# Tanh recurrence with compensated early steps, then a quantised gated feed-forward

A Trainium2 kernel in raw Bass, and a series of changes to it. Each change is traced through the code, then its result is given.

The kernel runs 32 recurrent tanh steps and then a quantised gated feed-forward block with a residual add. In the first 11 steps each of 128 links is a rank-one product: the tensor engine forms a grid-rounded part, which the scalar engine copies to `p1` and Pool sums into the eight-slot ring `H`, and then the remainder, which the vector engine folds through `low`, `r` and the carry `A`. After every eight links an amount in `shift` moves from `A` into the ring, and after 128 links the vector engine evaluates tanh in 135 waited operations. The other 21 steps use plain matmuls and the scalar engine's `Tanh`, followed by scale, round and matmul stages. Counting semaphores, in the first 11 steps with thresholds in `t`, `i`, `half`, `m`, `g` and `u`, order the engines; an initial `CREDIT` of eight links lets the first pass through each ring go ahead.

## The inputs

The reference program's inputs, by name, type and shape:

~~~text
x: float32 [128, 32, 128]
cond_1024: float32 [128, 128]
L0_cond_Wx: float32 [128, 128]
L0_cond_Wh: float32 [128, 128]
L0_cond_b: float32 [128]
L0_ffn_w_gate: float32 [384, 128]
L0_ffn_w_up: float32 [384, 128]
L0_ffn_w_down: float32 [128, 384]
~~~

## The kernel

This version passes the check below.

~~~python
from contextlib import ExitStack
import concourse.bass as bass
from concourse import mybir
F32 = mybir.dt.float32
F32R = mybir.dt.float32r
ALU = mybir.AluOpType
ACT = mybir.ActivationFunctionType
AX = mybir.AxisListType
P = 128
EXACT = 11
GRID = 2.0 ** -19
GRID_BIAS = 1.5 * 2.0 ** 23 * GRID
COND_SCALE = 8.0
Q4 = 4
RING = 8
TANH_CLAMP = 7.99881172180175781
TANH_SMALL = 0.0004
TANH_NUM = [-2.76076847742355e-16, 2.00018790482477e-13, -8.60467152213735e-11,
            5.12229709037114e-08, 1.48572235717979e-05, 6.37261928875436e-04,
            4.89352455891786e-03]
TANH_DEN = [1.19825839466702e-06, 1.18534705686654e-04, 2.26843463243900e-03,
            4.89352518554385e-03]
ROUND_BIAS = 1.5 * 2.0 ** 23
SETUP_ZEROED = 8
SETUP_DONE = SETUP_ZEROED + 4 + 2 * 7 + 2 * 7 + 2
TAIL_OPS = 9 + 6 * 17 + 24
def exact_steps(nc, x_sb, hsT, ident, x, cond, Wx, Wh, b):
    with ExitStack() as ctx:
        def sb(name, shape, dt=F32):
            return ctx.enter_context(nc.sbuf_tensor(name, shape, dt))
        def psum(name, shape):
            return ctx.enter_context(nc.psum_tensor(name, shape, F32))
        def sem(name):
            return ctx.enter_context(nc.semaphore(name))
        products = [psum(f"products{i}", [P, 2, Q4, P]) for i in range(2)]
        split_T = psum("split_T", [P, 2, 4, P])
        state_T = psum("state_T", [P, 512])
        moving = [sb(f"moving{c}", [P, 4, 32, P], F32R) for c in range(2)]
        st_all = [sb(f"st_all{c}", [P, 4, P], F32R) for c in range(2)]
        st_hh = [sb(f"st_hh{c}", [P, 4, P], F32R) for c in range(2)]
        st_ll = [sb(f"st_ll{c}", [P, 4, P], F32R) for c in range(2)]
        st_hl = [sb(f"st_hl{c}", [P, 4, P], F32R) for c in range(2)]
        bias_in = sb("bias_in", [P, P], F32R)
        bias_out = sb("bias_out", [P, P], F32R)
        ones = sb("ones", [P, 1, P], F32R)
        x_now = sb("x_now", [P, 4, 2, 64], F32R)
        h_split = sb("h_split", [P, 4, 2, 64], F32R)
        p1 = [sb(f"p1_{i}", [P, 2, Q4, P]) for i in range(2)]
        H = sb("H", [P, RING, 2, P])
        H_moved = sb("H_moved", [P, 2, P])
        A = sb("A", [P, 2, P])
        low = sb("low", [P, 2, P])
        r = sb("r", [P, 2, P])
        shift = [sb(f"shift{i}", [P, 2, P]) for i in range(2)]
        h_now = sb("h_now", [P, P])
        b_rows = sb("b_rows", [P, P])
        hscale = sb("hscale", [P, 1])
        spare = [EXACT + 1]
        def in_spare(shape):
            slots = 1
            for n in shape[1:-1]:
                slots *= n
            v = hsT[:, spare[0]:spare[0] + slots, :]
            spare[0] += slots
            assert spare[0] <= hsT.shape[1]
            if len(shape) == 2:
                return v.rearrange("p a n -> p (a n)")
            if len(shape) == 5:
                return v.rearrange("p (a b c) n -> p a b c n", a=shape[1], b=shape[2])
            return v
        z, zc, sq, small1 = (in_spare([P, P]) for _ in range(4))
        poly, prod, rsum, back = (in_spare([P, 2, P]) for _ in range(4))
        cross = in_spare([P, 2, 2, 2, P])
        sq_split = H[:, 1, :, :].bitcast(F32R)
        poly_split = H[:, 2:4, :, :].bitcast(F32R)
        coef = sb("coef", [P, 7, 2])
        small = sb("small", [P, P])
        w_piece = [H[:, 2 * c:2 * c + 2, :, :].bitcast(F32R).rearrange("p a b h -> p (a b) h") for c in range(2)]
        mask = sb("mask", [P, 32])
        x_in, cond_in, w_in, b_in = sem("x_in"), sem("cond_in"), sem("w_in"), sem("b_in")
        mask_ready = sem("mask_ready")
        setup_done = sem("setup_done")
        act_setup = sem("act_setup")
        split_ready = sem("split_ready")
        x_high = sem("x_high")
        x_low = sem("x_low")
        transposed = sem("transposed")
        stationary_ready = sem("stationary_ready")
        state_stored = sem("state_stored")
        p1_ready = sem("p1_ready")
        p1_copied = sem("p1_copied")
        p2_ready = sem("p2_ready")
        grid_sum = sem("grid_sum")
        moved = sem("moved")
        low_done = sem("low_done")
        rounded = sem("rounded")
        carried = sem("carried")
        shift_made = sem("shift_made")
        shifted = sem("shifted")
        tanh_op = sem("tanh_op")
        LINKS = P
        BLOCKS = LINKS // RING
        QUADS = LINKS // Q4
        CREDIT = RING
        SHIFTS = BLOCKS + 3
        block = ctx.enter_context(nc.Block())
        @block.sync
        def _(sp):
            sp.dma_start(x_sb[:, :, :], x).then_inc(x_in, 16)
            sp.dma_start(h_now[:, :], cond).then_inc(cond_in, 16)
            for c, W in enumerate((Wx, Wh)):
                for q in range(4):
                    sp.dma_start(p1[c][32 * q:32 * q + 32, 0, :, :],
                                 W.rearrange("(g j) h -> j g h", j=32)).then_inc(w_in, 16)
            sp.dma_start(b_rows[:, :], b.partition_broadcast(P)).then_inc(b_in, 16)
        @block.gpsimd
        def _(pool):
            nc.gpsimd.memset(mask[:, :], 0.0).then_inc(mask_ready, 1)
            nc.gpsimd.memset(ident[:, :], 0.0).then_inc(mask_ready, 1)
            pool.wait_ge(mask_ready, 2)
            for q in range(4):
                nc.gpsimd.affine_select(out=mask[32 * q:32 * q + 32, :], in_=mask[32 * q:32 * q + 32, :],
                                        compare_op=ALU.not_equal, fill=1.0, base=0, pattern=[[-1, 32]],
                                        channel_multiplier=1).then_inc(mask_ready, 1)
                pool.wait_ge(mask_ready, q + 3)
            nc.gpsimd.affine_select(out=ident[:, :], in_=ident[:, :], compare_op=ALU.not_equal, fill=1.0,
                                    base=0, pattern=[[-1, P]], channel_multiplier=1).then_inc(mask_ready, 1)
            pool.wait_ge(x_in, 16)
            pool.wait_ge(setup_done, SETUP_DONE)
            with pool.Fori(0, EXACT) as t:
                pool.wait_ge(x_high, t + 1)
                nc.gpsimd.tensor_tensor(x_now[:, :, :, 32:64], x_sb[:, bass.ds(t, 1), :]
                                        .rearrange("p t (g j) -> p g t j", j=32).broadcast_to([P, 4, 2, 32]),
                                        x_now[:, :, :, 0:32].bitcast(F32), ALU.subtract).then_inc(x_low, 1)
                pool.wait_ge(carried, CREDIT + t * LINKS)
                pool.wait_ge(shift_made, t * SHIFTS + 3)
                nc.gpsimd.tensor_tensor(H[:, RING - 1, :, :], shift[0][:, :, :], shift[0][:, :, :],
                                        ALU.add).then_inc(moved, 1)
                with pool.Fori(0, BLOCKS // 2) as i:
                    for half in range(2):
                        pool.wait_ge(shift_made, t * SHIFTS + i * 2 + (half + 3))
                        pool.wait_ge(moved, t * (BLOCKS + 1) + i * 2 + (half + 1))
                        pool.wait_ge(grid_sum, CREDIT + t * LINKS + i * (2 * RING) + half * RING)
                        nc.gpsimd.tensor_tensor(H_moved[:, :, :], H[:, RING - 1, :, :], shift[1 - half][:, :, :],
                                                ALU.add).then_inc(moved, 1)
                        for m in range(RING):
                            k = i * (2 * RING) + (half * RING + m)
                            if m % Q4 == 0:
                                pool.wait_ge(p1_copied, t * QUADS + i * 4 + (2 * half + m // Q4 + 1))
                            pool.wait_ge(carried, t * LINKS + k + 1)
                            if m == 0:
                                pool.wait_ge(moved, t * (BLOCKS + 1) + i * 2 + (half + 2))
                            else:
                                pool.wait_ge(grid_sum, CREDIT + t * LINKS + k)
                            nc.gpsimd.tensor_tensor(
                                H[:, m, :, :], H_moved[:, :, :] if m == 0 else H[:, m - 1, :, :],
                                p1[m // Q4][:, :, m % Q4, :], ALU.add).then_inc(grid_sum, 1)
        @block.scalar
        def _(act):
            act.wait_ge(x_in, 16)
            act.wait_ge(setup_done, SETUP_DONE)
            with act.Fori(0, EXACT) as t:
                nc.scalar.copy(x_now[:, :, :, 0:32], x_sb[:, bass.ds(t, 1), :]
                               .rearrange("p t (g j) -> p g t j", j=32).broadcast_to([P, 4, 2, 32])).then_inc(x_high, 1)
                act.wait_ge(transposed, t + 1)
                for c in range(2):
                    nc.scalar.copy(st_all[c][:, :, :], split_T[:, c, :, :])
                    nc.scalar.mul(st_hh[c][0:32, :, :], split_T[0:32, c, :, :], -1.0)
                    nc.scalar.mul(st_ll[c][32:64, :, :], split_T[32:64, c, :, :], -1.0)
                    nc.scalar.mul(st_hl[c][64:128, :, :], split_T[64:128, c, :, :], -1.0) \
                        .then_inc(stationary_ready, 1)
                nc.scalar.copy(hsT[:, bass.ds(t, 1), :], state_T[:, 0:P].rearrange("p (a n) -> p a n", a=1)) \
                    .then_inc(state_stored, 1)
                with act.Fori(0, BLOCKS) as i:
                    for u in range(2):
                        act.wait_ge(p1_ready, t * QUADS + i * 2 + (u + 1))
                        act.wait_ge(grid_sum, t * LINKS + i * RING + (u * Q4 + Q4))
                        nc.scalar.copy(p1[u][:, :, :, :], products[u][:, :, :, :]).then_inc(p1_copied, 1)
            act.wait_ge(transposed, EXACT + 1)
            nc.scalar.copy(hsT[:, EXACT, :], state_T[:, 0:P]).then_inc(state_stored, 1)
        @block.tensor
        def _(pe):
            ones_quad = ones[:, :, :].broadcast_to([P, Q4, P])
            def transpose_state():
                nc.tensor.transpose(state_T[:, 0:P], h_now[:, :], ident[:, :]).then_inc(transposed, 1)
            pe.wait_ge(mask_ready, 7)
            pe.wait_ge(setup_done, SETUP_DONE)
            with pe.Fori(0, EXACT) as t:
                pe.wait_ge(split_ready, t + 1)
                pe.wait_ge(x_low, t + 1)
                for c, split in ((0, x_now), (1, h_split)):
                    for g in range(4):
                        nc.tensor.transpose(split_T[:, c, g, :],
                                            split[:, g, :, :].bitcast(F32).rearrange("p a b -> p (a b)"),
                                            ident[:, :])
                transpose_state()
                for g in range(4):
                    with pe.Fori(0, 4) as i:
                        pe.wait_ge(stationary_ready, t * 2 + 2)
                        for u in range(2):
                            pe.wait_ge(low_done, t * LINKS + i * RING + (g * 32 + u * Q4 + Q4))
                            for c in range(2):
                                out = products[u][:, c, :, :]
                                rhs = moving[c][:, g, bass.ds(i * RING + u * Q4, Q4), :]
                                nc.tensor.matmul(out, bias_in[:, :], ones_quad, start=True, stop=False)
                                nc.tensor.matmul(out, st_all[c][:, g, :], rhs, start=False, stop=False)
                                last = nc.tensor.matmul(out, bias_out[:, :], ones_quad, start=False, stop=True)
                            last.then_inc(p1_ready, 1)
                            pe.wait_ge(p1_copied, t * QUADS + i * 2 + (g * 8 + u + 1))
                            for c in range(2):
                                out = products[u][:, c, :, :]
                                rhs = moving[c][:, g, bass.ds(i * RING + u * Q4, Q4), :]
                                for st in (st_hh, st_hl, st_ll):
                                    last = nc.tensor.matmul(out, st[c][:, g, :], rhs, start=False,
                                                            stop=(st is st_ll), skip_group_check=True)
                            last.then_inc(p2_ready, 1)
            pe.wait_ge(split_ready, EXACT + 1)
            pe.wait_ge(state_stored, EXACT)
            transpose_state()
        @block.vector
        def _(dve):
            n_setup = [0]
            def setup(ins):
                n_setup[0] += 1
                ins.then_inc(setup_done, 1)
                dve.wait_ge(setup_done, n_setup[0])
            def f(ap):
                return ap.bitcast(F32)
            for c in range(2):
                for st in (st_hh, st_hl, st_ll):
                    setup(nc.vector.memset(f(st[c][:, :, :]), 0.0))
            setup(nc.vector.memset(f(bias_in[:, :]), 0.0))
            setup(nc.vector.memset(f(bias_out[:, :]), 0.0))
            assert n_setup[0] == SETUP_ZEROED
            setup(nc.vector.memset(f(bias_in[0:1, :]), GRID_BIAS))
            setup(nc.vector.memset(f(bias_out[0:1, :]), -GRID_BIAS))
            setup(nc.vector.memset(f(ones[:, :, :]), 1.0))
            setup(nc.vector.memset(hscale[:, :], COND_SCALE))
            for j, (a, bb) in enumerate(zip(TANH_NUM, [1.0, 1.0, 1.0] + TANH_DEN)):
                setup(nc.vector.memset(coef[:, j, 0:1], a))
                setup(nc.vector.memset(coef[:, j, 1:2], bb))
            dve.wait_ge(w_in, 16 * 8)
            dve.wait_ge(mask_ready, 7)
            for c in range(2):
                w = p1[c][:, 0, :, :]
                setup(nc.vector.tensor_copy(w_piece[c][:, :, :], w))
                for q in (1, 2):
                    s = slice(32 * q, 32 * q + 32)
                    setup(nc.vector.tensor_tensor(w_piece[c][s, :, :], w[s, :, :],
                                                  f(w_piece[c][s, :, :]), ALU.subtract))
                for g in range(4):
                    setup(nc.vector.tensor_tensor(
                        moving[c][:, g, :, :],
                        f(w_piece[c][:, g, :]).rearrange("p (a h) -> p a h", a=1).broadcast_to([P, 32, P]),
                        mask[:, :].rearrange("p (k a) -> p k a", a=1).broadcast_to([P, 32, P]), ALU.mult))
            dve.wait_ge(cond_in, 16)
            setup(nc.vector.tensor_scalar(h_now[:, :], h_now[:, :], 1.0 / COND_SCALE, None, ALU.mult))
            n_op = [0]
            now = [None]
            def op(ins):
                n_op[0] += 1
                ins.then_inc(tanh_op, 1)
                dve.wait_ge(tanh_op, now[0] * TAIL_OPS + n_op[0] if now[0] is not None else n_op[0])
            hv = h_now[:, :].rearrange("p (g a j) -> p g a j", a=1, j=32).broadcast_to([P, 4, 2, 32])
            h_hi, h_lo = h_split[:, :, :, 0:32], h_split[:, :, :, 32:64]
            setup(nc.vector.tensor_copy(h_hi, hv))
            nc.vector.tensor_tensor(h_lo, hv, f(h_hi), ALU.subtract) \
                .then_inc(split_ready, 1)
            assert n_setup[0] == SETUP_DONE
            nc.vector.memset(A[:, :, :], 0.0).then_inc(carried, CREDIT)
            nc.vector.memset(low[:, :, :], 0.0).then_inc(low_done, CREDIT)
            nc.vector.memset(r[:, :, :], 0.0).then_inc(grid_sum, CREDIT)
            dve.wait_ge(b_in, 16)
            with dve.Fori(0, EXACT) as t:
                now[0] = t
                n_op[0] = 0
                dve.wait_ge(carried, CREDIT + t * LINKS)
                dve.wait_ge(low_done, CREDIT + t * LINKS)
                nc.vector.memset(A[:, :, :], 0.0).then_inc(shift_made, 1)
                nc.vector.memset(shift[0][:, :, :], 0.0).then_inc(shift_made, 1)
                nc.vector.memset(shift[1][:, :, :], 0.0).then_inc(shift_made, 1)
                with dve.Fori(0, BLOCKS // 2) as i:
                    for half in range(2):
                        dve.wait_ge(shift_made, t * SHIFTS + i * 2 + (half + 3))
                        dve.wait_ge(carried, CREDIT + t * LINKS + i * (2 * RING) + half * RING)
                        nc.vector.tensor_tensor(A[:, :, :], A[:, :, :], shift[1 - half][:, :, :],
                                                ALU.subtract).then_inc(shifted, 1)
                        dve.wait_ge(shifted, t * BLOCKS + i * 2 + (half + 1))
                        for m in range(RING):
                            k = i * (2 * RING) + (half * RING + m)
                            if m % Q4 == 0:
                                dve.wait_ge(p2_ready, t * QUADS + i * 4 + (2 * half + m // Q4 + 1))
                            if m:
                                dve.wait_ge(carried, CREDIT + t * LINKS + k)
                            if m == Q4:
                                nc.vector.tensor_scalar(shift[half][:, :, :], A[:, :, :], GRID_BIAS, -GRID_BIAS,
                                                        ALU.add, ALU.add).then_inc(shift_made, 1)
                            nc.vector.tensor_tensor(low[:, :, :], A[:, :, :], products[m // Q4][:, :, m % Q4, :],
                                                    ALU.subtract).then_inc(low_done, 1)
                            dve.wait_ge(grid_sum, CREDIT + t * LINKS + k + 1)
                            dve.wait_ge(low_done, CREDIT + t * LINKS + k + 1)
                            nc.vector.tensor_tensor(r[:, :, :], H[:, m, :, :], low[:, :, :],
                                                    ALU.add).then_inc(rounded, 1)
                            dve.wait_ge(rounded, t * LINKS + k + 1)
                            nc.vector.tensor_tensor(A[:, :, :], r[:, :, :], H[:, m, :, :],
                                                    ALU.subtract).then_inc(carried, 1)
                dve.wait_ge(shift_made, t * SHIFTS + SHIFTS)
                op(nc.vector.tensor_tensor(zc[:, :], r[:, 0, :], b_rows[:, :], ALU.add))
                op(nc.vector.scalar_tensor_tensor(out=z[:, :], in0=r[:, 1, :], scalar=hscale[:, 0:1],
                                                  in1=zc[:, :], op0=ALU.mult, op1=ALU.add))
                op(nc.vector.memset(hscale[:, :], 1.0))
                op(nc.vector.tensor_scalar(zc[:, :], z[:, :], -TANH_CLAMP, TANH_CLAMP, ALU.max, ALU.min))
                op(nc.vector.tensor_tensor(sq[:, :], zc[:, :], zc[:, :], ALU.mult))
                def split(dst_hi, dst_lo, src):
                    op(nc.vector.tensor_copy(dst_hi, src))
                    op(nc.vector.tensor_tensor(dst_lo, src, f(dst_hi), ALU.subtract))
                split(sq_split[:, 0, :], sq_split[:, 1, :], sq[:, :])
                op(nc.vector.memset(poly[:, 0, :], TANH_NUM[0]))
                op(nc.vector.memset(poly[:, 1, :], TANH_DEN[0]))
                sq_b = sq[:, :].rearrange("p (a n) -> p a n", a=1)
                for j in range(1, 7):
                    lanes = 1 if j < 4 else 2
                    shape = [P, lanes, P]
                    v = poly[:, 0:lanes, :]
                    add = coef[:, j, 0:lanes].rearrange("p (a b) -> p a b", b=1).broadcast_to(shape)
                    split(poly_split[:, 0, 0:lanes, :], poly_split[:, 1, 0:lanes, :], v)
                    op(nc.vector.tensor_tensor(prod[:, 0:lanes, :], sq_b.broadcast_to(shape), v, ALU.mult))
                    op(nc.vector.tensor_tensor(rsum[:, 0:lanes, :], prod[:, 0:lanes, :], add, ALU.add))
                    op(nc.vector.tensor_tensor(back[:, 0:lanes, :], rsum[:, 0:lanes, :], add, ALU.subtract))
                    for s in range(2):
                        sp_ = f(sq_split[:, s, :]).rearrange("p (a n) -> p a n", a=1).broadcast_to(shape)
                        for u in range(2):
                            op(nc.vector.tensor_tensor(cross[:, s, u, 0:lanes, :], sp_,
                                                       f(poly_split[:, u, 0:lanes, :]), ALU.mult))
                    rest = cross[:, 0, 0, 0:lanes, :]
                    op(nc.vector.tensor_tensor(rest, rest, back[:, 0:lanes, :], ALU.subtract))
                    for s, u in ((0, 1), (1, 0), (1, 1)):
                        op(nc.vector.tensor_tensor(rest, rest, cross[:, s, u, 0:lanes, :], ALU.add))
                    op(nc.vector.tensor_tensor(back[:, 0:lanes, :], rsum[:, 0:lanes, :],
                                               back[:, 0:lanes, :], ALU.subtract))
                    op(nc.vector.tensor_tensor(back[:, 0:lanes, :], add, back[:, 0:lanes, :], ALU.subtract))
                    op(nc.vector.tensor_tensor(rest, rest, back[:, 0:lanes, :], ALU.add))
                    op(nc.vector.tensor_tensor(v, rsum[:, 0:lanes, :], rest, ALU.add))
                num, den, rcp, q0, rem = poly[:, 0, :], poly[:, 1, :], prod[:, 0, :], prod[:, 1, :], back[:, 0, :]
                op(nc.vector.tensor_tensor(num, zc[:, :], num, ALU.mult))
                op(nc.vector.reciprocal(rcp, den))
                op(nc.vector.tensor_tensor(q0, num, rcp, ALU.mult))
                split(poly_split[:, 0, 0, :], poly_split[:, 1, 0, :], q0)
                split(poly_split[:, 0, 1, :], poly_split[:, 1, 1, :], den)
                first = True
                for s in range(2):
                    for u in range(2):
                        op(nc.vector.tensor_tensor(back[:, 1, :], f(poly_split[:, s, 0, :]),
                                                   f(poly_split[:, u, 1, :]), ALU.mult))
                        op(nc.vector.tensor_tensor(rem, num if first else rem, back[:, 1, :], ALU.subtract))
                        first = False
                op(nc.vector.tensor_tensor(rem, rem, rcp, ALU.mult))
                op(nc.vector.tensor_scalar(small1[:, :], z[:, :], -TANH_SMALL, None, ALU.is_gt))
                op(nc.vector.scalar_tensor_tensor(out=small[:, :], in0=z[:, :], scalar=TANH_SMALL,
                                                  in1=small1[:, :], op0=ALU.is_lt, op1=ALU.mult))
                op(nc.vector.tensor_scalar(small1[:, :], small[:, :], -1.0, 1.0, ALU.mult, ALU.add))
                op(nc.vector.tensor_tensor(z[:, :], z[:, :], small[:, :], ALU.mult))
                op(nc.vector.tensor_tensor(q0, q0, rem, ALU.add))
                op(nc.vector.tensor_tensor(q0, q0, small1[:, :], ALU.mult))
                op(nc.vector.tensor_tensor(h_now[:, :], q0, z[:, :], ALU.add))
                op(nc.vector.tensor_copy(h_hi, hv))
                assert n_op[0] == TAIL_OPS, n_op[0]
                nc.vector.tensor_tensor(h_lo, hv, f(h_hi), ALU.subtract) \
                    .then_inc(split_ready, 1)
def rest(nc, x_sb, hsT, ident, Wx, Wh, b, w_gate, w_up, w_down, out):
    T = 32
    I = w_gate.shape[0]
    M = I // P
    TOK = T * P
    CH = 512
    NCH = TOK // CH
    QMAX = 32767.0
    with ExitStack() as ctx:
        def sb(name, shape, dt=F32):
            return ctx.enter_context(nc.sbuf_tensor(name, shape, dt))
        def psum(name, shape):
            return ctx.enter_context(nc.psum_tensor(name, shape, F32))
        def sem(name):
            return ctx.enter_context(nc.semaphore(name))
        REST = T - EXACT
        wx = sb("wx", [P, P])
        wh = sb("wh", [P, P])
        b_col = sb("b_col", [P, 1])
        b_use = sb("b_use", [P, 1])
        xT = sb("xT", [P, REST, P])
        w_raw = sb("w_raw", [P, 3, M, P])
        w_amax = sb("w_amax", [P, 3, M * 4])
        w_scale = sb("w_scale", [P, 3, M * 4])
        w_inv = sb("w_inv", [P, 3, M * 4])
        wT = sb("wT", [P, 3, M, P])
        up = sb("up", [P, M, TOK])
        gate = sb("gate", [P, M, TOK])
        sig = [sb(f"sig{i}", [P, TOK]) for i in range(2)]
        amax = sb("amax", [P, 5, 2 * M * NCH])
        peak = sb("peak", [P, 5])
        peak_all = sb("peak_all", [P, 5])
        scale = sb("scale", [P, 5])
        inv = sb("inv", [P, 5])
        z_ps = psum("z_ps", [P, 512])
        t_ps = [psum(f"t_ps{i}", [P, 512]) for i in range(2)]
        y_ps = [psum(f"y_ps{i}", [P, 512]) for i in range(4)]
        w_in = sem("w2_in")
        wd_in = sem("wd_in")
        turned = sem("turned")
        turned_out = sem("turned_out")
        z_ready = sem("z_ready")
        state_ready = sem("state_ready")
        w_ready = sem("w_ready")
        v_op = sem("v_op")
        peak_ready = sem("peak_ready")
        peak_shared = sem("peak_shared")
        h_quantised = sem("h_quantised")
        y_ready = sem("y_ready")
        y_copied = sem("y_copied")
        y_peaked = sem("y_peaked")
        gate_quantised = sem("gate_quantised")
        sig_ready = sem("sig_ready")
        o_quantised = sem("o_quantised")
        down_ready = sem("down_ready")
        summed = sem("summed")
        stored = sem("stored")
        block = ctx.enter_context(nc.Block())
        XG = (REST + 3) // 4
        tokens = hsT[:, 1:T + 1, :].rearrange("p t n -> p (t n)")
        HS, UP, GATE, GS, O = range(5)
        @block.sync
        def _(sp):
            sp.dma_start(wx[:, :], Wx).then_inc(w_in, 16)
            sp.dma_start(wh[:, :], Wh).then_inc(w_in, 16)
            sp.dma_start(b_col[:, :], b.rearrange("(h a) -> h a", a=1)).then_inc(w_in, 16)
            sp.dma_start(w_raw[:, 0, :, :], w_up.rearrange("(m o) i -> o m i", o=P)).then_inc(wd_in, 16)
            sp.dma_start(w_raw[:, 1, :, :], w_gate.rearrange("(m o) i -> o m i", o=P)).then_inc(wd_in, 16)
            sp.dma_start(w_raw[:, 2, :, :], w_down.rearrange("o (m i) -> o m i", i=P)).then_inc(wd_in, 16)
            for c in range(NCH):
                sp.wait_ge(summed, c + 1)
                sp.dma_start(out[:, 4 * c:4 * c + 4, :], x_sb[:, 4 * c:4 * c + 4, :]).then_inc(stored, 16)
            sp.wait_ge(stored, 16 * NCH)
        @block.tensor
        def _(pe):
            for j in range(XG):
                if j >= 2:
                    pe.wait_ge(turned_out, j - 1)
                for u in range(min(4, REST - 4 * j)):
                    last = nc.tensor.transpose(t_ps[j % 2][:, u * P:(u + 1) * P],
                                               x_sb[:, EXACT + 4 * j + u, :], ident[:, :])
                last.then_inc(turned, 1)
            pe.wait_ge(w_in, 48)
            pe.wait_ge(turned_out, XG)
            with pe.Fori(0, REST) as t:
                pe.wait_ge(state_ready, t + 1)
                nc.tensor.matmul(z_ps[:, 0:P], wx[:, :], xT[:, bass.ds(t, 1), :], start=True, stop=False)
                nc.tensor.matmul(z_ps[:, 0:P], wh[:, :], hsT[:, bass.ds(t + EXACT, 1), :],
                                 start=False, stop=True).then_inc(z_ready, 1)
            pe.wait_ge(w_ready, 1)
            for j in range(3):
                if XG + j >= 2:
                    pe.wait_ge(turned_out, XG + j - 1)
                for m in range(M):
                    last = nc.tensor.transpose(t_ps[(XG + j) % 2][:, m * P:(m + 1) * P],
                                               w_raw[:, j, m, :], ident[:, :])
                last.then_inc(turned, 1)
            pe.wait_ge(turned_out, XG + 3)
            n = 0
            for c in range(NCH):
                pe.wait_ge(h_quantised, c + 1)
                for j in range(2):
                    for m in range(M):
                        if n >= 4:
                            pe.wait_ge(y_copied, n - 3)
                        nc.tensor.matmul(y_ps[n % 4][:, :], wT[:, j, m, :], tokens[:, c * CH:(c + 1) * CH],
                                         start=True, stop=True).then_inc(y_ready, 1)
                        n += 1
            for c in range(NCH):
                pe.wait_ge(o_quantised, c + 1)
                if c >= 4:
                    pe.wait_ge(summed, c - 3)
                for u in range(4):
                    for m in range(M):
                        last = nc.tensor.matmul(y_ps[c % 4][:, u * P:(u + 1) * P],
                                                up[:, m, c * CH + u * P:c * CH + (u + 1) * P],
                                                wT[:, 2, m, :], start=(m == 0), stop=(m == M - 1))
                last.then_inc(down_ready, 1)
        @block.scalar
        def _(act):
            act.wait_ge(w_in, 48)
            nc.scalar.copy(b_use[:, :], b_col[:, :]).then_inc(state_ready, 1)
            act.wait_ge(state_ready, 1)
            with act.Fori(0, REST) as t:
                act.wait_ge(z_ready, t + 1)
                nc.scalar.activation(hsT[:, bass.ds(t + (EXACT + 1), 1), :],
                                     z_ps[:, 0:P].rearrange("p (a n) -> p a n", a=1), ACT.Tanh,
                                     bias=b_use[:, 0:1]).then_inc(state_ready, 1)
            n = 0
            for c in range(NCH):
                for dst in (up, gate):
                    for m in range(M):
                        act.wait_ge(y_ready, n + 1)
                        nc.scalar.copy(dst[:, m, c * CH:(c + 1) * CH], y_ps[n % 4][:, :]).then_inc(y_copied, 1)
                        n += 1
            for m in range(M):
                act.wait_ge(gate_quantised, m + 1)
                if m >= 2:
                    act.wait_ge(peak_ready, 3 + m - 1)
                nc.scalar.activation(sig[m % 2][:, :], gate[:, m, :], ACT.Sigmoid).then_inc(sig_ready, 1)
        @block.gpsimd
        def _(pool):
            for i, n in ((HS, 1), (UP, 2), (GATE, 2), (GS, 2 + M + 1), (O, 2 + M + 2)):
                pool.wait_ge(peak_ready, n)
                nc.gpsimd.partition_all_reduce(peak_all[:, i:i + 1], peak[:, i:i + 1], P,
                                               bass.bass_isa.ReduceOp.absmax).then_inc(peak_shared, 1)
        @block.vector
        def _(dve):
            n_op = [0]
            def op(ins):
                n_op[0] += 1
                ins.then_inc(v_op, 1)
                dve.wait_ge(v_op, n_op[0])
            for j in range(XG):
                dve.wait_ge(turned, j + 1)
                w = min(4, REST - 4 * j)
                nc.vector.tensor_copy(xT[:, 4 * j:4 * j + w, :].rearrange("p t n -> p (t n)"),
                                      t_ps[j % 2][:, 0:w * P]).then_inc(turned_out, 1)
            dve.wait_ge(wd_in, 48)
            wb = w_raw[:, :, :, :].rearrange("p j m (b i) -> p (j m b) i", i=32)
            sc = [v[:, :, :].rearrange("p j b -> p (j b)") for v in (w_amax, w_scale, w_inv)]
            per_w = [v.rearrange("p (b a) -> p b a", a=1).broadcast_to([P, 3 * M * 4, 32]) for v in sc]
            op(nc.vector.tensor_reduce(sc[0], wb, AX.X, ALU.max, apply_absolute_value=True))
            op(nc.vector.tensor_scalar(sc[1], sc[0], 1.0 / 7.0, 1e-12, ALU.mult, ALU.max))
            op(nc.vector.reciprocal(sc[2], sc[1]))
            op(nc.vector.tensor_tensor(wb, wb, per_w[2], ALU.mult))
            op(nc.vector.tensor_scalar(wb, wb, ROUND_BIAS, -ROUND_BIAS, ALU.add, ALU.add))
            op(nc.vector.tensor_scalar(wb, wb, -8.0, 7.0, ALU.max, ALU.min))
            nc.vector.tensor_tensor(wb, wb, per_w[1], ALU.mult).then_inc(w_ready, 1)
            for j in range(3):
                dve.wait_ge(turned, XG + j + 1)
                nc.vector.tensor_copy(wT[:, j, :, :].rearrange("p m o -> p (m o)"),
                                      t_ps[(XG + j) % 2][:, 0:M * P]).then_inc(turned_out, 1)
            def scales(i, n):
                dve.wait_ge(peak_shared, n)
                op(nc.vector.tensor_scalar(scale[:, i:i + 1], peak_all[:, i:i + 1], 1.0 / QMAX, 1e-12,
                                           ALU.mult, ALU.max))
                op(nc.vector.reciprocal(inv[:, i:i + 1], scale[:, i:i + 1]))
            def quantise(v, i, done=None, by=1):
                op(nc.vector.tensor_scalar(v, v, inv[:, i:i + 1], ROUND_BIAS, ALU.mult, ALU.add))
                last = nc.vector.tensor_scalar(v, v, ROUND_BIAS, scale[:, i:i + 1], ALU.subtract, ALU.mult)
                if done is None:
                    op(last)
                else:
                    last.then_inc(done, by)
            dve.wait_ge(state_ready, REST + 1)
            nc.vector.tensor_reduce(peak[:, HS:HS + 1], tokens, AX.X, ALU.max,
                                    apply_absolute_value=True).then_inc(peak_ready, 1)
            scales(HS, 1)
            for c in range(NCH):
                quantise(tokens[:, c * CH:(c + 1) * CH], HS, h_quantised)
            for n in range(2 * M * NCH):
                c, j, m = n // (2 * M), n // M % 2, n % M
                dve.wait_ge(y_copied, n + 1)
                at = c * M + m
                y = (up, gate)[j][:, m, c * CH:(c + 1) * CH]
                nc.vector.tensor_reduce(amax[:, UP + j, at:at + 1], y, AX.X, ALU.max,
                                        apply_absolute_value=True).then_inc(y_peaked, 1)
            dve.wait_ge(y_peaked, 2 * M * NCH)
            op(nc.vector.tensor_reduce(peak[:, UP:UP + 1], amax[:, UP, 0:M * NCH], AX.X, ALU.max))
            nc.vector.tensor_reduce(peak[:, GATE:GATE + 1], amax[:, GATE, 0:M * NCH], AX.X,
                                    ALU.max).then_inc(peak_ready, 1)
            scales(UP, 2)
            scales(GATE, 3)
            dve.wait_ge(y_copied, 2 * M * NCH)
            for m in range(M):
                quantise(gate[:, m, :], GATE, gate_quantised)
            for m in range(M):
                quantise(up[:, m, :], UP)
                s, g = sig[m % 2][:, :], gate[:, m, :]
                dve.wait_ge(sig_ready, m + 1)
                op(nc.vector.tensor_scalar(s, s, 65536.0, ROUND_BIAS, ALU.mult, ALU.add))
                op(nc.vector.tensor_scalar(s, s, ROUND_BIAS, 65535.0, ALU.subtract, ALU.min))
                op(nc.vector.scalar_tensor_tensor(out=g, in0=s, scalar=1.0 / 65536.0, in1=g,
                                                  op0=ALU.mult, op1=ALU.mult))
                nc.vector.tensor_reduce(amax[:, GS, m:m + 1], g, AX.X, ALU.max,
                                        apply_absolute_value=True).then_inc(peak_ready, 1)
            dve.wait_ge(peak_ready, 2 + M)
            nc.vector.tensor_reduce(peak[:, GS:GS + 1], amax[:, GS, 0:M], AX.X, ALU.max).then_inc(peak_ready, 1)
            scales(GS, 4)
            for m in range(M):
                quantise(gate[:, m, :], GS)
                op(nc.vector.tensor_tensor(up[:, m, :], gate[:, m, :], up[:, m, :], ALU.mult))
                op(nc.vector.tensor_reduce(amax[:, O, m:m + 1], up[:, m, :], AX.X, ALU.max,
                                           apply_absolute_value=True))
            nc.vector.tensor_reduce(peak[:, O:O + 1], amax[:, O, 0:M], AX.X, ALU.max).then_inc(peak_ready, 1)
            scales(O, 5)
            for c in range(NCH):
                quantise(up[:, :, c * CH:(c + 1) * CH], O, o_quantised)
            for c in range(NCH):
                dve.wait_ge(down_ready, c + 1)
                xv = x_sb[:, 4 * c:4 * c + 4, :].rearrange("p t d -> p (t d)")
                nc.vector.tensor_tensor(xv, xv, y_ps[c % 4][:, :], ALU.add).then_inc(summed, 1)
def build(nc, x, cond, Wx, Wh, b, w_gate, w_up, w_down, out):
    with ExitStack() as ctx:
        x_sb = ctx.enter_context(nc.sbuf_tensor("x_sb", [P, 32, P], F32))
        hsT = ctx.enter_context(nc.sbuf_tensor("hsT", [P, 33, P], F32))
        ident = ctx.enter_context(nc.sbuf_tensor("ident", [P, P], F32))
        exact_steps(nc, x_sb, hsT, ident, x, cond, Wx, Wh, b)
        rest(nc, x_sb, hsT, ident, Wx, Wh, b, w_gate, w_up, w_down, out)
def kernel(x, cond_1024, L0_cond_Wx, L0_cond_Wh, L0_cond_b, L0_ffn_w_gate, L0_ffn_w_up, L0_ffn_w_down):
    import numpy as np
    import concourse.bacc as bacc
    from concourse.bass_utils import run_bass_kernel_spmd
    nc = bacc.Bacc("TRN2", target_bir_lowering=False, num_devices=1)
    given = dict(x=x, cond=cond_1024, Wx=L0_cond_Wx, Wh=L0_cond_Wh, b=L0_cond_b, w_gate=L0_ffn_w_gate,
                 w_up=L0_ffn_w_up, w_down=L0_ffn_w_down)
    arrays = {f"in_{k}": np.ascontiguousarray(v) for k, v in given.items()}
    ins = [nc.dram_tensor(k, v.shape, F32, kind="ExternalInput").ap() for k, v in arrays.items()]
    out = nc.dram_tensor("out", arrays["in_x"].shape, F32, kind="ExternalOutput").ap()
    build(nc, *ins, out)
    return run_bass_kernel_spmd(nc, [arrays], core_ids=[0]).results[0]["out"]
~~~

## The check

Each version is built for the chip and then run in the instruction-level simulator with its race detector on. The run must end, and the outputs must be finite and agree with the reference within bounds. A version can fail by a data race (a PSUM bank conflict among them), a semaphore race, a deadlock, NaN or inf, wrong values, a read of memory that it has not written, or a refusal by the build. The simulator fills memory that was never written with NaN and refuses most reads of bytes that still belong to an earlier tile.

## Change 1, to the kernel above

~~~diff
--- before.py
+++ after.py
@@ -133,7 +133,7 @@
                                         .rearrange("p t (g j) -> p g t j", j=32).broadcast_to([P, 4, 2, 32]),
                                         x_now[:, :, :, 0:32].bitcast(F32), ALU.subtract).then_inc(x_low, 1)
                 pool.wait_ge(carried, CREDIT + t * LINKS)
-                pool.wait_ge(shift_made, t * SHIFTS + 3)
+                pool.wait_ge(shift_made, t * SHIFTS + 2)
                 nc.gpsimd.tensor_tensor(H[:, RING - 1, :, :], shift[0][:, :, :], shift[0][:, :, :],
                                         ALU.add).then_inc(moved, 1)
                 with pool.Fori(0, BLOCKS // 2) as i:
~~~

The change lowers the Pool engine's `shift_made` threshold ahead of its first write to `H[:, RING - 1, :, :]` in each step from `t * SHIFTS + 3` to `t * SHIFTS + 2`. Two things are to be checked: whether the zeroing of `shift[0]` is complete once that count is reached, and whether the zeroing of `shift[1]` is complete before `H_moved` is first formed from it.

`SHIFTS = BLOCKS + 3` is 19. In each step the vector engine raises `shift_made` once for each of three memsets, of `A`, `shift[0]` and `shift[1]` in that order, and once in each of 16 blocks. Its loop over the blocks is followed by `dve.wait_ge(shift_made, t * SHIFTS + SHIFTS)`, so the count is exactly 19t when step t's memsets issue. The Trainium skill's PSUM page states that VectorE's queue is strict FIFO and that an engine's update fires on completion. A count of 19t + 2 therefore means that `A` and `shift[0]` are cleared. The add into `H[:, RING - 1, :, :]` reads `shift[0]` as both inputs and nothing else, so it writes zeros. The slot's earlier readers stay behind the unchanged `carried` wait above it.

`H_moved` is first formed at `i` = 0, `half` = 0, from `shift[1 - half]`, which is `shift[1]`. Ahead of it stands `pool.wait_ge(shift_made, t * SHIFTS + i * 2 + (half + 3))`, a threshold of 19t + 3. The third increment of the step belongs to the memset of `shift[1]`, so that buffer is zero before Pool reads it.

Verdict: it passes the check.

Result: the version passed the check.

## Change 2, to the kernel above

~~~diff
--- before.py
+++ after.py
@@ -3,6 +3,7 @@
 from concourse import mybir
 F32 = mybir.dt.float32
 F32R = mybir.dt.float32r
+U32 = mybir.dt.uint32
 ALU = mybir.AluOpType
 ACT = mybir.ActivationFunctionType
 AX = mybir.AxisListType
@@ -23,7 +24,7 @@
 ROUND_BIAS = 1.5 * 2.0 ** 23
 SETUP_ZEROED = 8
 SETUP_DONE = SETUP_ZEROED + 4 + 2 * 7 + 2 * 7 + 2
-TAIL_OPS = 9 + 6 * 17 + 24
+TAIL_OPS = 9 + 6 * 17 + 21
 def exact_steps(nc, x_sb, hsT, ident, x, cond, Wx, Wh, b):
     with ExitStack() as ctx:
         def sb(name, shape, dt=F32):
@@ -71,10 +72,10 @@
         z, zc, sq, small1 = (in_spare([P, P]) for _ in range(4))
         poly, prod, rsum, back = (in_spare([P, 2, P]) for _ in range(4))
         cross = in_spare([P, 2, 2, 2, P])
-        sq_split = H[:, 1, :, :].bitcast(F32R)
-        poly_split = H[:, 2:4, :, :].bitcast(F32R)
+        sq_split = sb("sq_split", [P, 2, P], F32R)
+        poly_split = sb("poly_split", [P, 2, 2, P], F32R)
         coef = sb("coef", [P, 7, 2])
-        small = sb("small", [P, P])
+        small = sb("small", [P, P], U32)
         w_piece = [H[:, 2 * c:2 * c + 2, :, :].bitcast(F32R).rearrange("p a b h -> p (a b) h") for c in range(2)]
         mask = sb("mask", [P, 32])
         x_in, cond_in, w_in, b_in = sem("x_in"), sem("cond_in"), sem("w_in"), sem("b_in")
~~~

The change gives `sq_split` and `poly_split` buffers of their own instead of views of `H`, makes `small` a `uint32` buffer, and lowers `TAIL_OPS` by three. Two things are to be checked: whether the instructions that write and read `small` get the same zeros and ones through the new dtype, and whether `TAIL_OPS` equals the number of `op` calls made in one step.

`small` is written by a `scalar_tensor_tensor` whose result is the product of two comparisons, 0 or 1. The Trainium skill's VectorE page says that compute is fp32 and integer operands are converted, so both values survive `uint32`.

`op` is called 9 times before the loop over `j`, 17 times in each of its 6 trips and 24 times after it: 135. `TAIL_OPS` is now 9 + 102 + 21 = 132, so `assert n_op[0] == TAIL_OPS, n_op[0]` is a fault. It stands in the vector block, after all of `exact_steps`' allocations.

Those come first. The SBUF page gives 224 KiB per partition less 16 KiB of DMA scratch, 212992 bytes. `x_sb`, `hsT` and `ident` take 33792, `moving` 131072, the stationary buffers 16384, the biases and `ones` 1536, `x_now` and `h_split` 4096, `p1` 8192, `H` 8192, `H_moved`, `A`, `low` and `r` 4096, `shift` 2048, `h_now`, `b_rows` and `hscale` 1028. With 1024 for `sq_split` that is 211460. No more than 1532 bytes remain, and `poly_split` needs 2 * 2 * 128 * 4 = 2048, so its allocation fails.

Verdict: the build refuses it.

Result: the version was refused by the build.

~~~text
AssertionError: ran out of SBUF while allocating tensor poly_split (dt.float32r[128, 2, 2, 128]); need 2048B, have 1344B (base=228000, top=229344)
  line 621, in kernel: build(nc, *ins, out)
  line 609, in build: exact_steps(nc, x_sb, hsT, ident, x, cond, Wx, Wh, b)
  line 76, in exact_steps: poly_split = sb("poly_split", [P, 2, 2, P], F32R)
  line 31, in sb: return ctx.enter_context(nc.sbuf_tensor(name, shape, dt))
~~~

## Change 3, to the kernel above

~~~diff
--- before.py
+++ after.py
@@ -132,7 +132,7 @@
                 nc.gpsimd.tensor_tensor(x_now[:, :, :, 32:64], x_sb[:, bass.ds(t, 1), :]
                                         .rearrange("p t (g j) -> p g t j", j=32).broadcast_to([P, 4, 2, 32]),
                                         x_now[:, :, :, 0:32].bitcast(F32), ALU.subtract).then_inc(x_low, 1)
-                pool.wait_ge(carried, CREDIT + t * LINKS)
+                pool.wait_ge(carried, 2 * CREDIT + t * (2 * LINKS))
                 pool.wait_ge(shift_made, t * SHIFTS + 3)
                 nc.gpsimd.tensor_tensor(H[:, RING - 1, :, :], shift[0][:, :, :], shift[0][:, :, :],
                                         ALU.add).then_inc(moved, 1)
@@ -147,7 +147,7 @@
                             k = i * (2 * RING) + (half * RING + m)
                             if m % Q4 == 0:
                                 pool.wait_ge(p1_copied, t * QUADS + i * 4 + (2 * half + m // Q4 + 1))
-                            pool.wait_ge(carried, t * LINKS + k + 1)
+                            pool.wait_ge(carried, t * (2 * LINKS) + k * 2 + 2)
                             if m == 0:
                                 pool.wait_ge(moved, t * (BLOCKS + 1) + i * 2 + (half + 2))
                             else:
@@ -198,7 +198,7 @@
                     with pe.Fori(0, 4) as i:
                         pe.wait_ge(stationary_ready, t * 2 + 2)
                         for u in range(2):
-                            pe.wait_ge(low_done, t * LINKS + i * RING + (g * 32 + u * Q4 + Q4))
+                            pe.wait_ge(low_done, t * (2 * LINKS) + i * (2 * RING) + 2 * (g * 32 + u * Q4 + Q4))
                             for c in range(2):
                                 out = products[u][:, c, :, :]
                                 rhs = moving[c][:, g, bass.ds(i * RING + u * Q4, Q4), :]
@@ -267,22 +267,22 @@
             nc.vector.tensor_tensor(h_lo, hv, f(h_hi), ALU.subtract) \
                 .then_inc(split_ready, 1)
             assert n_setup[0] == SETUP_DONE
-            nc.vector.memset(A[:, :, :], 0.0).then_inc(carried, CREDIT)
-            nc.vector.memset(low[:, :, :], 0.0).then_inc(low_done, CREDIT)
+            nc.vector.memset(A[:, :, :], 0.0).then_inc(carried, 2 * CREDIT)
+            nc.vector.memset(low[:, :, :], 0.0).then_inc(low_done, 2 * CREDIT)
             nc.vector.memset(r[:, :, :], 0.0).then_inc(grid_sum, CREDIT)
             dve.wait_ge(b_in, 16)
             with dve.Fori(0, EXACT) as t:
                 now[0] = t
                 n_op[0] = 0
-                dve.wait_ge(carried, CREDIT + t * LINKS)
-                dve.wait_ge(low_done, CREDIT + t * LINKS)
+                dve.wait_ge(carried, 2 * CREDIT + t * (2 * LINKS))
+                dve.wait_ge(low_done, 2 * CREDIT + t * (2 * LINKS))
                 nc.vector.memset(A[:, :, :], 0.0).then_inc(shift_made, 1)
                 nc.vector.memset(shift[0][:, :, :], 0.0).then_inc(shift_made, 1)
                 nc.vector.memset(shift[1][:, :, :], 0.0).then_inc(shift_made, 1)
                 with dve.Fori(0, BLOCKS // 2) as i:
                     for half in range(2):
                         dve.wait_ge(shift_made, t * SHIFTS + i * 2 + (half + 3))
-                        dve.wait_ge(carried, CREDIT + t * LINKS + i * (2 * RING) + half * RING)
+                        dve.wait_ge(carried, 2 * CREDIT + t * (2 * LINKS) + i * (4 * RING) + half * 2 * RING)
                         nc.vector.tensor_tensor(A[:, :, :], A[:, :, :], shift[1 - half][:, :, :],
                                                 ALU.subtract).then_inc(shifted, 1)
                         dve.wait_ge(shifted, t * BLOCKS + i * 2 + (half + 1))
@@ -290,20 +290,24 @@
                             k = i * (2 * RING) + (half * RING + m)
                             if m % Q4 == 0:
                                 dve.wait_ge(p2_ready, t * QUADS + i * 4 + (2 * half + m // Q4 + 1))
-                            if m:
-                                dve.wait_ge(carried, CREDIT + t * LINKS + k)
                             if m == Q4:
+                                dve.wait_ge(carried, 2 * CREDIT + t * (2 * LINKS) + k * 2)
                                 nc.vector.tensor_scalar(shift[half][:, :, :], A[:, :, :], GRID_BIAS, -GRID_BIAS,
                                                         ALU.add, ALU.add).then_inc(shift_made, 1)
-                            nc.vector.tensor_tensor(low[:, :, :], A[:, :, :], products[m // Q4][:, :, m % Q4, :],
-                                                    ALU.subtract).then_inc(low_done, 1)
+                            for c in range(2):
+                                if m:
+                                    dve.wait_ge(carried, 2 * CREDIT + t * (2 * LINKS) + k * 2 + (c - 1))
+                                nc.vector.tensor_tensor(low[:, c, :], A[:, c, :], products[m // Q4][:, c, m % Q4, :],
+                                                        ALU.subtract).then_inc(low_done, 1)
                             dve.wait_ge(grid_sum, CREDIT + t * LINKS + k + 1)
-                            dve.wait_ge(low_done, CREDIT + t * LINKS + k + 1)
-                            nc.vector.tensor_tensor(r[:, :, :], H[:, m, :, :], low[:, :, :],
-                                                    ALU.add).then_inc(rounded, 1)
-                            dve.wait_ge(rounded, t * LINKS + k + 1)
-                            nc.vector.tensor_tensor(A[:, :, :], r[:, :, :], H[:, m, :, :],
-                                                    ALU.subtract).then_inc(carried, 1)
+                            for c in range(2):
+                                dve.wait_ge(low_done, 2 * CREDIT + t * (2 * LINKS) + k * 2 + (c + 1))
+                                nc.vector.tensor_tensor(r[:, c, :], H[:, m, c, :], low[:, c, :],
+                                                        ALU.add).then_inc(rounded, 1)
+                            for c in range(2):
+                                dve.wait_ge(rounded, t * (2 * LINKS) + k * 2 + (c + 1))
+                                nc.vector.tensor_tensor(A[:, c, :], r[:, c, :], H[:, m, c, :],
+                                                        ALU.subtract).then_inc(carried, 1)
                 dve.wait_ge(shift_made, t * SHIFTS + SHIFTS)
                 op(nc.vector.tensor_tensor(zc[:, :], r[:, 0, :], b_rows[:, :], ALU.add))
                 op(nc.vector.scalar_tensor_tensor(out=z[:, :], in0=r[:, 1, :], scalar=hscale[:, 0:1],
~~~

The change splits the vector engine's `low`, `r` and `A` instructions of each link into one per half `c`, and rescales the counts of `low_done`, `rounded` and `carried`. Two things are to be checked: whether each wait inside a link covers the half of `A`, `low` or `r` read next, and whether the Pool and tensor engines' thresholds still stand for both halves of the intended link.

`low_done` and `carried` start at `2 * CREDIT` = 16 and gain two per link, `c` = 0 first. Taken past the base 16 + 256t, `low[:, 0, :]` of link k waits for `carried` at 2k - 1, the increment of link k - 1's `A[:, 0, :]`; `c` = 1 waits for 2k. At `m` = 0 the block's subtraction waits for 2k and is itself awaited through `shifted`. `r[:, c, :]` waits for `low_done` at 2k + c + 1, and `A[:, c, :]` for `rounded` at 256t + 2k + c + 1, each the half it reads. The shift at `m == Q4` reads both halves and waits for 2k.

Pool's threshold `t * (2 * LINKS) + k * 2 + 2`, less the credit of 16, is 2(k - 7) in the step: both halves of links 0 to k - 8, on the vector engine the last user of slot `m` in `H`. Its step-start threshold 16 + 256t is every earlier link. For a quad starting at link n = 32g + 8i + 4u the tensor engine waits for 2(n + 4), less 16 is 2(n - 4): both halves through link n - 5, the last reader of `products[u]`.

Verdict: it passes the check.

Result: the version passed the check.

## Change 4, to the kernel above

~~~diff
--- before.py
+++ after.py
@@ -282,7 +282,6 @@
                 with dve.Fori(0, BLOCKS // 2) as i:
                     for half in range(2):
                         dve.wait_ge(shift_made, t * SHIFTS + i * 2 + (half + 3))
-                        dve.wait_ge(carried, CREDIT + t * LINKS + i * (2 * RING) + half * RING)
                         nc.vector.tensor_tensor(A[:, :, :], A[:, :, :], shift[1 - half][:, :, :],
                                                 ALU.subtract).then_inc(shifted, 1)
                         dve.wait_ge(shifted, t * BLOCKS + i * 2 + (half + 1))
~~~

The change removes the vector engine's wait on `carried` ahead of the subtraction of `shift[1 - half]` from `A` at the start of each block. Two things are to be checked: whether the remaining wait on `shift_made` orders the writes of `shift[1 - half]` before that read, and whether the preceding link's write of `A` is complete before the subtraction reads `A`.

`shift_made` gains three per step from the memsets and then one per block, at `m == Q4`. At block b = 2i + half the wait asks for 19t + b + 3, so the shifts of blocks 0 to b - 1 are written. The last of these is `shift[1 - half]`, made at link 4 of block b - 1, and that operand is ordered.

The other operand is `A`. Link 7 of block b - 1 ends with the subtraction of `H[:, m, :, :]` from `r` into `A`, whose increment brings `carried` to 8 + 128t + 8b. The next vector instruction is the subtraction of `shift[1 - half]`, and the one wait between them is on `shift_made`, met by an instruction three links earlier. `if m:` tests `carried` only inside a block. Block 0 is covered, because the memset of `A` is one of the three counted; block 1 is the first that is not.

The Trainium skill's VectorE page states that the DRAIN does not make a same-engine read-after-write safe. The read of `A` is thus unordered against link 7's write: a race, with stale values of `A` possible on the chip.

Verdict: it fails with a data race.

Result: the version failed with a data race.

~~~text
RaceCondition: Single-core race (core 0)
READ(A) without proper synchronization with prior op WRITE(A) which is DVE instruction #75, but this READ is only synchronized with DVE instructions through #74.
Prior Instruction I-1035 : DVE TensorTensor wait:S[rounded]>=R[DVE_tmp_1032] out=[dt.float32@A_set:[[256, 128], [1, 256]]] in=[dt.float32@r_set:[[256, 128], [1, 256]], dt.float32@H_set+1792:[[2048, 128], [1, 256]]] op=AluOpType.subtract  update:S[carried]++1
Current Instruction I-1039 : DVE TensorTensor wait:S[shift_made]>=R[DVE_tmp_1036] out=[dt.float32@A_set:[[256, 128], [1, 256]]] in=[dt.float32@A_set:[[256, 128], [1, 256]], dt.float32@shift0_set:[[256, 128], [1, 256]]] op=AluOpType.subtract  update:S[shifted]++1
~~~

## Change 5, to the kernel above

~~~diff
--- before.py
+++ after.py
@@ -292,9 +292,6 @@
                                 dve.wait_ge(p2_ready, t * QUADS + i * 4 + (2 * half + m // Q4 + 1))
                             if m:
                                 dve.wait_ge(carried, CREDIT + t * LINKS + k)
-                            if m == Q4:
-                                nc.vector.tensor_scalar(shift[half][:, :, :], A[:, :, :], GRID_BIAS, -GRID_BIAS,
-                                                        ALU.add, ALU.add).then_inc(shift_made, 1)
                             nc.vector.tensor_tensor(low[:, :, :], A[:, :, :], products[m // Q4][:, :, m % Q4, :],
                                                     ALU.subtract).then_inc(low_done, 1)
                             dve.wait_ge(grid_sum, CREDIT + t * LINKS + k + 1)
@@ -304,6 +301,9 @@
                             dve.wait_ge(rounded, t * LINKS + k + 1)
                             nc.vector.tensor_tensor(A[:, :, :], r[:, :, :], H[:, m, :, :],
                                                     ALU.subtract).then_inc(carried, 1)
+                        dve.wait_ge(carried, CREDIT + t * LINKS + i * (2 * RING) + (half + 1) * RING)
+                        nc.vector.tensor_scalar(shift[half][:, :, :], A[:, :, :], GRID_BIAS, -GRID_BIAS,
+                                                ALU.add, ALU.add).then_inc(shift_made, 1)
                 dve.wait_ge(shift_made, t * SHIFTS + SHIFTS)
                 op(nc.vector.tensor_tensor(zc[:, :], r[:, 0, :], b_rows[:, :], ALU.add))
                 op(nc.vector.scalar_tensor_tensor(out=z[:, :], in0=r[:, 1, :], scalar=hscale[:, 0:1],
~~~

The change moves the computation of `shift[half]` from link `Q4` of a block to the block's end, behind a wait on `carried`. Two things are to be checked: whether the amount subtracted from `A` equals the amount added into `H_moved` at the same block boundary, and whether the `shift_made` thresholds still order each `shift[half]` write before its readers without a cycle of waits.

Each block now ends with one `tensor_scalar` into `shift[half]`, taken from `A` after all eight links. At the next block's start the vector engine subtracts `shift[1 - half]` from `A`, and Pool adds `shift[1 - half]` to `H[:, RING - 1, :, :]` to form `H_moved`. `half` alternates, so both name the buffer just written, which no block writes again sooner than two blocks later. The same grid-rounded amount leaves `A` and enters the ring, and their sum is kept.

`shift_made` still gains 3 + 16 = 19 per step. Block b waits on both engines for 19t + b + 3, the memsets and the shifts of blocks 0 to b - 1. Block b's shift waits for `carried` at 8 + 128t + 8(b + 1), its own links. Those need Pool's sums, whose `carried` waits less the credit reach only block b - 1, and matmuls whose `low_done` waits reach link n - 5 for a quad starting at n. None needs block b's shift, so no circle forms. Pool's previous read of `shift[half]`, at block b - 1 or, for block 0, at the start of the step, precedes the sums that the vector engine awaited through `grid_sum`.

Verdict: it passes the check.

Result: the version passed the check.

## Change 6, to the kernel above

~~~diff
--- before.py
+++ after.py
@@ -187,6 +187,7 @@
             pe.wait_ge(setup_done, SETUP_DONE)
             with pe.Fori(0, EXACT) as t:
                 pe.wait_ge(split_ready, t + 1)
+                pe.wait_ge(state_stored, t)
                 pe.wait_ge(x_low, t + 1)
                 for c, split in ((0, x_now), (1, h_split)):
                     for g in range(4):
@@ -194,9 +195,9 @@
                                             split[:, g, :, :].bitcast(F32).rearrange("p a b -> p (a b)"),
                                             ident[:, :])
                 transpose_state()
+                pe.wait_ge(stationary_ready, t * 2 + 2)
                 for g in range(4):
                     with pe.Fori(0, 4) as i:
-                        pe.wait_ge(stationary_ready, t * 2 + 2)
                         for u in range(2):
                             pe.wait_ge(low_done, t * LINKS + i * RING + (g * 32 + u * Q4 + Q4))
                             for c in range(2):
~~~

The change adds a tensor engine wait for `state_stored` to reach `t` at the start of each step, and hoists the `stationary_ready` wait out of the loops over `g` and `i`. Two things are to be checked: whether the scalar engine can bring `state_stored` to `t` without anything from step `t`, and whether one `stationary_ready` wait covers every stationary buffer for all the step's matmuls.

`state_stored` gains one per scalar-engine step, on the copy from `state_T` into `hsT`. In step t - 1 that copy stands behind a `transposed` count of t, which `transpose_state()` of step t - 1 supplies, and ahead of that step's block loop. Step 0 waits for 0, and each later step for a copy fed by a transpose already issued. The t-th increment needs nothing from step t, so the wait closes no circle.

`stationary_ready` gains two per step, each on the `nc.scalar.mul` into `st_hl[c]`. The writes to `st_all[c]`, `st_hh[c]` and `st_ll[c]` precede it in a queue that the Trainium skill's PSUM page calls strict FIFO, so 2t + 2 covers all eight buffers. The threshold contains neither `g` nor `i` and the count only rises, so the 16 trips tested one condition; a test ahead of them orders every matmul of the step. The next writes to the buffers wait for `transposed` at t + 2, raised by step t + 1's transpose after these matmuls in program order.

Verdict: it passes the check.

Result: the version passed the check.

## Change 7, on top of change 5

~~~diff
--- before.py
+++ after.py
@@ -292,6 +292,9 @@
                                 dve.wait_ge(p2_ready, t * QUADS + i * 4 + (2 * half + m // Q4 + 1))
                             if m:
                                 dve.wait_ge(carried, CREDIT + t * LINKS + k)
+                            if m == Q4:
+                                nc.vector.tensor_scalar(shift[half][:, :, :], A[:, :, :], GRID_BIAS, -GRID_BIAS,
+                                                        ALU.add, ALU.add).then_inc(shift_made, 1)
                             nc.vector.tensor_tensor(low[:, :, :], A[:, :, :], products[m // Q4][:, :, m % Q4, :],
                                                     ALU.subtract).then_inc(low_done, 1)
                             dve.wait_ge(grid_sum, CREDIT + t * LINKS + k + 1)
~~~

The change restores the computation of `shift[half]` at link `Q4` while keeping the one at the block's end, so both write `shift[half]` and increment `shift_made`. Two things are to be checked: whether the increments of `shift_made` per step agree with `SHIFTS` and every threshold built on it, and whether the Pool and vector engines read the same completed value of `shift[half]`.

Each block now raises `shift_made` twice, so a step adds 3 + 2 * 16 = 35, while `SHIFTS` is 19 and block b's threshold, 19t + b + 3, counts one per block. In block 0 of step 0 the write of `shift[0]` at `m == Q4` brings the count to 4. Pool's block 1 asks for exactly 4, so the link-4 value admits it.

Pool's other waits there are on its own work: `moved`, and `grid_sum` at 8 + 8, its sums for links 0 to 7, whose `carried` thresholds 1 to 8 the credit meets. Pool can therefore be reading `shift[0]` for `H_moved` when the vector engine reaches the end of block 0. That engine last heard from Pool through `grid_sum` at 16, which covers the sum for link 7 and not the `H_moved` add behind it, and its `carried` wait counts only its own instructions. The second write to `shift[0]` is unordered against Pool's read: a race.

Block 1's subtraction also reads `shift[0]` with its threshold of 4 met before that write completes, but it issues after the write, which is met first.

Verdict: it fails with a data race.

Result: the version failed with a data race.

~~~text
RaceCondition: Single-core race (core 0)
WRITE(shift0) without proper synchronization with prior op READ(shift0) which is Pool instruction #25, but this WRITE is only synchronized with Pool instructions through #24.
Prior Instruction I-243 :  PL TensorTensor wait:S[grid_sum]>=R[Pool_tmp_240] out=[dt.float32@H_moved_set:[[256, 128], [1, 256]]] in=[dt.float32@H_set+1792:[[2048, 128], [1, 256]], dt.float32@shift0_set:[[256, 128], [1, 256]]] op=AluOpType.add  update:S[moved]++1
[cut]
~~~

## Change 8, on top of change 3

~~~diff
--- before.py
+++ after.py
@@ -274,8 +274,8 @@
             with dve.Fori(0, EXACT) as t:
                 now[0] = t
                 n_op[0] = 0
-                dve.wait_ge(carried, 2 * CREDIT + t * (2 * LINKS))
-                dve.wait_ge(low_done, 2 * CREDIT + t * (2 * LINKS))
+                dve.wait_ge(carried, CREDIT + t * LINKS)
+                dve.wait_ge(low_done, CREDIT + t * LINKS)
                 nc.vector.memset(A[:, :, :], 0.0).then_inc(shift_made, 1)
                 nc.vector.memset(shift[0][:, :, :], 0.0).then_inc(shift_made, 1)
                 nc.vector.memset(shift[1][:, :, :], 0.0).then_inc(shift_made, 1)
~~~

The change sets the vector engine's waits on `carried` and `low_done` at the start of each step to `CREDIT + t * LINKS`, half the former thresholds. Two things are to be checked: whether the previous step's last accesses to both halves of `A` are complete before `memset` clears it, and whether its last accesses to `low` are complete before the new step first writes `low`.

The memset of `A` ahead of the loop adds `2 * CREDIT` = 16 to `carried` in one increment, and that of `low` adds 16 to `low_done`, so at t = 0 a threshold of 8 is met only by the finished memset. For t of 1 or more the full count is 16 + 256t and 8 + 128t is half of it, so the wait no longer covers link 127. Between that link's two `A[:, c, :]` writes and the clearing `memset`, however, stand the 135 `op` calls of the tail, each a vector instruction followed by `dve.wait_ge(tanh_op, ...)`. The Trainium skill's PSUM page states that VectorE's queue is strict FIFO and that updates fire on completion, so a wait met by one of these later instructions also covers the two writes, and none of the 135 touches `A`. Both halves are complete.

The last readers of `low` are link 127's two `r[:, c, :]` instructions. `A[:, 1, :]` of that link waits for `rounded` at 256(t - 1) + 254 + 2 = 256t, every `r` of the step, so they finish before the tail starts. The next write to `low` comes at link 0, further on, behind the `shifted` wait.

Verdict: it passes the check.

Result: the version passed the check.
